# Re-timing of the final blend, the unprocessed-token scaling and the rank steps over the last slots of the Vector and Pool streams

A Trainium2 kernel in raw Bass, reviewed for correctness before it was run.

## The reference

~~~python
import numpy as np
import jax
import jax.numpy as jnp
def _softmax(x, axis=-1):
    return jax.nn.softmax(x, axis=axis)
def _gelu(x):
    return jax.nn.gelu(x, approximate=True)
def _silu(x):
    return jax.nn.silu(x)
def _sigmoid(x):
    return jax.nn.sigmoid(x)
def _layernorm(x, axis=-1, eps=1e-05):
    m = jnp.mean(x, axis=axis, keepdims=True)
    v = jnp.var(x, axis=axis, keepdims=True)
    return (x - m) / jnp.sqrt(v + eps)
def _scatter_add(tgt, idx, src, axis=0):
    return tgt.at[idx].add(src)
def _segment_sum(src, seg, n):
    return jax.ops.segment_sum(src, seg, n)
kernel_name = 'mk_xattn_ffn_d1_seqx_r4_ac5f2b'
def setup_inputs(seed: int=0):
    np.random.seed(seed)
    _w = jnp.asarray
    def _rec_inputs():
        import jax
        import jax.numpy as jnp
        _rk = jax.random.key(seed)
        x = -0.0002928 + 1 * jax.random.normal(jax.random.fold_in(_rk, 1), (128, 128, 256), jnp.float32)
        _lenS = 128 - jax.random.randint(jax.random.fold_in(_rk, 7), (128,), 0, max(1, 128 // 4) + 1, jnp.int32)
        _lenS2 = 128 - jax.random.randint(jax.random.fold_in(_rk, 8), (128,), 0, max(1, 128 // 4) + 1, jnp.int32)
        _ctx_1024P = jax.random.normal(jax.random.fold_in(_rk, 11), (128, 16, 256), jnp.float32)
        _ctx_1024c = jax.random.dirichlet(jax.random.fold_in(_rk, 511), 0.3 * jnp.ones((16,), jnp.float32), (128, 128))
        _ctx_1024t = jnp.einsum('bsk,bkd->bsd', _ctx_1024c, _ctx_1024P)
        _ctx_1024t = _ctx_1024t * jax.lax.rsqrt(jnp.mean(jnp.square(_ctx_1024t)) + 1e-12) * 0.953939
        ctx_1024 = -1.39393e-06 + 0.999914 * (_ctx_1024t + 0.3 * jax.random.normal(jax.random.fold_in(_rk, 611), (128, 128, 256), jnp.float32))
        return (x, ctx_1024)
    x, ctx_1024 = _rec_inputs()
    def _L0_xattn_setup():
        import jax, jax.numpy as jnp
        import numpy as np
        import math
        B, T, E, H = (2, 512, 256, 16)
        D = E // H
        key = jax.random.key(seed)
        ks = jax.random.split(key, 8)
        s = 1.0 / math.sqrt(E)
        return {'input': jax.random.normal(ks[0], (B, T, E), jnp.float32), 'encoded_features': jax.random.normal(ks[1], (B, T, E), jnp.float32), 'Wq': jax.random.normal(ks[2], (E, E), jnp.float32) * s, 'bq': jnp.zeros((E,), jnp.float32), 'Wkv': jax.random.normal(ks[3], (E, 2 * E), jnp.float32) * s, 'bkv': jnp.zeros((2 * E,), jnp.float32), 'Wo': jax.random.normal(ks[4], (E, E), jnp.float32) * s, 'bo': jnp.zeros((E,), jnp.float32)}
    _L0_xattn_all = _L0_xattn_setup()
    _L0_xattn_in = {k: v for k, v in _L0_xattn_all.items() if k in ('Wq', 'bq', 'Wkv', 'bkv', 'Wo', 'bo')}
    del _L0_xattn_all
    def _L0_ffn_setup():
        import jax, jax.numpy as jnp
        import numpy as np
        CAPACITY_RATIO = 0.75
        key = jax.random.key(seed)
        k1, k2, k3 = jax.random.split(key, 3)
        B, L, D = (4, 2048, 256)
        x = jax.random.normal(k1, (B, L, D), dtype=jnp.float32)
        w_router = jax.random.normal(k2, (D,), dtype=jnp.float32) * 0.02
        w_block = jax.random.normal(k3, (D, D), dtype=jnp.float32) * 0.02
        return {'x': x, 'w_router': w_router, 'w_block': w_block}
    _L0_ffn_all = _L0_ffn_setup()
    _L0_ffn_in = {k: v for k, v in _L0_ffn_all.items() if k in ('w_router', 'w_block')}
    del _L0_ffn_all
    return {'x': x, 'ctx_1024': ctx_1024, 'L0_xattn_Wq': _L0_xattn_in['Wq'], 'L0_xattn_bq': _L0_xattn_in['bq'], 'L0_xattn_Wkv': _L0_xattn_in['Wkv'], 'L0_xattn_bkv': _L0_xattn_in['bkv'], 'L0_xattn_Wo': _L0_xattn_in['Wo'], 'L0_xattn_bo': _L0_xattn_in['bo'], 'L0_ffn_w_router': _L0_ffn_in['w_router'], 'L0_ffn_w_block': _L0_ffn_in['w_block']}
def reference(x, ctx_1024, L0_xattn_Wq, L0_xattn_bq, L0_xattn_Wkv, L0_xattn_bkv, L0_xattn_Wo, L0_xattn_bo, L0_ffn_w_router, L0_ffn_w_block):
    import jax
    import jax.numpy as jnp
    def _L0_xattn_ref(input, encoded_features, Wq, bq, Wkv, bkv, Wo, bo):
        import jax, jax.numpy as jnp
        import numpy as np
        import math
        B, T, E, H = (2, 512, 256, 16)
        D = E // H
        b, tq, _ = input.shape
        tk = encoded_features.shape[1]
        q = (input @ Wq + bq).reshape(b, tq, H, D).transpose(0, 2, 1, 3)
        kv = (encoded_features @ Wkv + bkv).reshape(b, tk, 2, H, D).transpose(2, 0, 3, 1, 4)
        k, v = (kv[0], kv[1])
        scores = jnp.einsum('bhqd,bhkd->bhqk', q, k) / math.sqrt(D)
        attn = jax.nn.softmax(scores, axis=2)
        out = jnp.einsum('bhqk,bhkd->bhqd', attn, v)
        out = out.transpose(0, 2, 1, 3).reshape(b, tq, H * D)
        return out @ Wo + bo
    def _L0_ffn_ref(x, w_router, w_block):
        import jax, jax.numpy as jnp
        import numpy as np
        CAPACITY_RATIO = 0.75
        B, L, D = x.shape
        k = max(1, int(L * CAPACITY_RATIO))
        scores = jnp.einsum('bld,d->bl', x, w_router)
        _, top_idx = jax.lax.top_k(scores, k)
        selected = jnp.take_along_axis(x, top_idx[:, :, None], axis=1)
        processed = jax.nn.gelu(jnp.einsum('bkd,de->bke', selected, w_block))
        batch_idx = jnp.arange(B)[:, None]
        out = x.at[batch_idx, top_idx].set(processed)
        return out
    x = x + _L0_xattn_ref(_layernorm(x, axis=-1), ctx_1024, L0_xattn_Wq, L0_xattn_bq, L0_xattn_Wkv, L0_xattn_bkv, L0_xattn_Wo, L0_xattn_bo)
    x = x + _L0_ffn_ref(_layernorm(x, axis=-1), L0_ffn_w_router, L0_ffn_w_block)
    return x
_drawn_inputs = setup_inputs
def setup_inputs(seed=0):
    import zlib
    import numpy as np
    out = dict(_drawn_inputs(seed))
    spreads = {'L0_xattn_bq': (0.0, 0.1), 'L0_xattn_bkv': (0.0, 0.1), 'L0_xattn_bo': (0.0, 0.1)}
    factors = {}
    for name, (base, spread) in spreads.items():
        noise = np.random.default_rng([zlib.crc32(name.encode()), seed]).standard_normal(out[name].shape)
        drawn = base * np.exp(spread * noise) if base else spread * noise
        out[name] = jnp.asarray(drawn.astype(out[name].dtype))
    for name, factor in factors.items():
        out[name] = (out[name] * factor).astype(out[name].dtype)
    return out
~~~

## The kernel before

This version passed the check below.

Parts that the change does not touch are left out, as marked.

~~~python
import math
from contextlib import ExitStack
import concourse.bass as bass
from concourse import mybir
def cross_attention_routed_ffn(
    nc: bass.Bass,
    x: bass.AP,
    ctx_in: bass.AP,
    w_q: bass.AP,
    b_q: bass.AP,
    w_kv: bass.AP,
    b_kv: bass.AP,
    w_o: bass.AP,
    b_o: bass.AP,
    w_router: bass.AP,
    w_block: bass.AP,
    out: bass.AP,
):
    f32 = mybir.dt.float32
    f32r = mybir.dt.float32r
    ALU = mybir.AluOpType
    ACT = mybir.ActivationFunctionType
    AX = mybir.AxisListType
    B, T, E = x.shape
    H = 16
    D = E // H
    P = 128
    C = E // P
    J = 4
    KEEP = int(T * 0.75)
    DROP = T - KEEP
    EPS = 1e-5
    LOWEST = -3.4028234663852886e38
    SCALE = 1.0 / D ** 0.5
    assert T == P and E == C * P and B % 16 == 0 and DROP % 8 == 0
    GROUP = 8
    R = 16
    CUBIC = 0.044715
    SLOPE = (2.0 / math.pi) ** 0.5
    ZW = E + 2
    TINY = 2.0 ** -126
    ctx = ExitStack()
    with ctx:
        def sb(name, shape, dt=f32):
            return ctx.enter_context(nc.sbuf_tensor(name, shape, dt))
        def sem(name):
            return ctx.enter_context(nc.semaphore(name))
# ... lines 48 to 58 left out
        o_sb = sb("o_sb", [P, 2, E])
        x1_sb = sb("x1_sb", [P, R, E])
        xt_hi = sb("xt_hi", [P, 2, E], f32r)
        xt_lo = sb("xt_lo", [P, 2, E], f32r)
        z_sb = sb("z_sb", [P, R, ZW])
        g_sb = sb("g_sb", [P, 4, E])
        w_hi = {n: sb(f"w_{n}_hi", [P, C, E], f32r) for n in "qkv"}
        w_lo = {n: sb(f"w_{n}_lo", [P, C, E], f32r) for n in "qkv"}
        w_o_sb = sb("w_o_sb", [P, C, E])
        w_z_sb = sb("w_z_sb", [P, C, ZW])
        w_z_hi = sb("w_z_hi", [P, C, ZW], f32r)
        w_z_lo = sb("w_z_lo", [P, C, ZW], f32r)
        bq_sb = sb("bq_sb", [P, C])
        bk_sb = sb("bk_sb", [P, C])
        bv_sb = sb("bv_sb", [P, E])
        bo_sb = sb("bo_sb", [P, E])
        ident = sb("ident", [P, P])
        minus_mean = sb("minus_mean", [P, P])
        minus_half = sb("minus_half", [P, 2])
        head_mask = sb("head_mask", [P, 2])
        bq_even_odd = sb("bq_even_odd", [P, 2, C])
        st1 = sb("st1", [P, R // 2, 6])
        neg_m1 = sb("neg_m1", [P, R])
        ve1 = sb("ve1", [P, R])
        rstd1 = sb("rstd1", [P, R])
        st2 = sb("st2", [P, R // 2, 6])
        st2_one = sb("st2_one", [P, 2, 6])
        ve2 = sb("ve2", [P, R])
        rstd2 = sb("rstd2", [P, R])
        neg_max = sb("neg_max", [P, 4, H])
        sums = sb("sums", [P, 4, C, 2, 2])
        recip = sb("recip", [P, 4, H])
        cand = sb("cand", [GROUP, T])
        top8 = sb("top8", [GROUP, 8])
        keep_row = sb("keep_row", [P, T])
        half_keep = sb("half_keep", [P, 2, GROUP])
        drop_rstd = sb("drop_rstd", [P, 2, GROUP])
        alpha = sb("alpha", [P, 2, GROUP])
        beta = sb("beta", [P, 2, GROUP])
        index_after = sb("index_after", [P, T])
        is_lower = sb("is_lower", [P, 4, T])
        lower = sb("lower", [P, R])
        last_half_keep = sb("last_half_keep", [P, R])
        last_drop_rstd = sb("last_drop_rstd", [P, R])
        last_alpha = sb("last_alpha", [P, R])
        last_beta = sb("last_beta", [P, R])
        count_mean_m2 = "p g (q k) -> p (g q) k"
        mean1 = st1[:, :, :].rearrange(count_mean_m2, q=2)[:, :, 1]
        m2_1 = st1[:, :, :].rearrange(count_mean_m2, q=2)[:, :, 2]
        mean2 = st2[:, :, :].rearrange(count_mean_m2, q=2)[:, :, 1]
        m2_2 = st2[:, :, :].rearrange(count_mean_m2, q=2)[:, :, 2]
        mean_var_one = st2[:, :, :].rearrange(count_mean_m2, q=2)[:, :, 1:3]
        raw = z_sb[:, :, :].rearrange("p b e -> p (b e)")
        raw_w, at = {}, 0
        for n in "qkv":
            raw_w[n] = raw[:, at:at + C * E].rearrange("p (c e) -> p c e", c=C)
            at += C * E
        ps_s = ctx.enter_context(nc.psum_tensor("ps_s", [P, J + 1, C, 2, T], f32))
        ps_t = ctx.enter_context(nc.psum_tensor("ps_t", [P, 512], f32))
        ps_a = ctx.enter_context(nc.psum_tensor("ps_a", [P, 512], f32))
        ps_q = ctx.enter_context(nc.psum_tensor("ps_q", [P, 512], f32))
        ps_attn, ps_v, ps_proj = ps_a[:, 0:E], ps_a[:, E:2 * E], ps_a[:, E:2 * E]
        ps_xt = ps_q[:, 0:E]
        ps_z = ps_t[:, 0:ZW]
        ps_fifth = ps_s[:, J, :, :, :].rearrange("p c q t -> p (c q t)")
        ps_cand, ps_keep, ps_mean = ps_fifth[0:GROUP, 0:T], ps_fifth[:, T:2 * T], ps_a[:, 0:ZW]
        def bank(b, j):
            return J if j == 0 and b % 2 == 1 else j
        def score_bank(j):
            return ps_s[:, j, :, :, :].rearrange("p c q t -> p (c q t)")
        RANKED = B - R
        RANKS_OF_SLOT = {B - 5: (B - 16, B - 15), B - 4: (B - 14, B - 13), B - 3: (B - 12, B - 11, B - 10),
                         B - 2: (B - 9, B - 8), B - 1: (B - 7, B - 6)}
        def ranked_through(s):
            return sum(len(v) for n, v in RANKS_OF_SLOT.items() if n <= s)
        def rank_tile(b):
            for s, batches in RANKS_OF_SLOT.items():
                if b in batches:
                    k = batches.index(b)
                    return score_bank(bank(s - 1, 0))[:, k * T:(k + 1) * T]
            return score_bank(J if b == B - 2 else 0)[:, 0:T]
        def attention_tile(b):
            return score_bank({B - 2: 1, B - 1: J}[b])[:, 0:E] if b >= B - 2 else ps_attn
        def projection_tile(b):
            return {B - 3: ps_q[:, 0:E], B - 1: score_bank(1)[:, 0:E]}.get(b, ps_proj)
        def x1_tile(b):
            return score_bank(3)[:, 0:E] if b in (B - 3, B - 1) else ps_xt
        def product_tile(b):
            return score_bank(2)[:, 0:ZW] if b in (B - 4, B - 2) else ps_z
        def finals_of_slot(s):
            if s <= B - 6:
                return (s - R,)
            return tuple(b for b in (B - 21 + 2 * (s - B + 5), B - 20 + 2 * (s - B + 5)))
        def inputs_bank(b):
            return ps_a if b in (1, 3) else ps_t
        def keys_bank(b):
            return ps_fifth if b == 0 else ps_q
        def stripes(b):
            return (b // 4 + b // 2 % 2) * 128
        def has(b):
            return 0 <= b < B
        def upto(b):
            return min(b + 1, B)
        def pair(b):
            return b % R // 2
        def landed(b):
            return b // R * 16 + 16
        x_in = [sem(f"x_in{i}") for i in range(8)]
        c_in = [sem(f"c_in{i}") for i in range(8)]
        stored = [sem(f"stored{i}") for i in range(8)]
        w_in = {n: sem(f"w_{n}_in") for n in "qkvoz"}
        qk_bias_in, vo_bias_in = sem("qk_bias_in"), sem("vo_bias_in")
        const_ready = sem("const_ready")
        mask_step = sem("mask_step")
        v_pad_zero = sem("v_pad_zero")
        bq_scaled, head_mask_ready, bq_even_odd_ready = sem("bq_scaled"), sem("head_mask_r"), sem("bq_eo_r")
        w_hi_ready = {n: sem(f"w_{n}_hi_ready") for n in "qkv"}
        w_lo_ready = {n: sem(f"w_{n}_lo_ready") for n in "qkv"}
        w_mean_mm, w_z_ready = sem("w_mean_mm"), sem("w_z_ready")
        w_z_hi_ready, w_z_lo_ready = sem("w_z_hi_ready"), sem("w_z_lo_ready")
        st1_ready, ve1_ready, rstd1_ready = sem("st1_r"), sem("ve1_r"), sem("rstd1_r")
        st2_ready, ve2_ready, rstd2_ready = sem("st2_r"), sem("ve2_r"), sem("rstd2_r")
        st2_one_ready, mean_var_one_ready = sem("st2_one_r"), sem("mean_var_one_r")
        xhat_ready = sem("xhat_ready")
        xb_ready = sem("xb_ready")
        t_mm = sem("t_mm")
        t_hi_ready = sem("t_hi_ready")
        t_lo_ready = sem("t_lo_ready")
        q_mm = sem("q_mm")
        q_raw_ready = sem("q_raw_ready")
        q_eo_zero = sem("q_eo_zero")
        q_eo_in = [sem(f"q_eo_in{i}") for i in range(2)]
        k_mm = sem("k_mm")
        k_ready = sem("k_ready")
        s_mm = [sem(f"s_mm{j}") for j in range(J)]
        max_ready = [sem(f"max_ready{j}") for j in range(J)]
        exp_ready = [sem(f"exp_ready{j}") for j in range(J)]
        recip_ready, recip_23_ready = sem("recip_ready"), sem("recip_23_ready")
        v_mm = sem("v_mm")
        v_ready = sem("v_ready")
        v_pad_ready = sem("v_pad_ready")
        a_mm = sem("a_mm")
        o_ready = sem("o_ready")
        o_mm = sem("o_mm")
        x1_ready = sem("x1_ready")
        xt_mm = sem("xt_mm")
        xt_hi_ready = sem("xt_hi_ready")
        xt_ready = sem("xt_ready")
        z_mm = sem("z_mm")
        z_ready = sem("z_ready")
        square_ready = sem("square_ready")
        factor_ready = sem("factor_ready")
        cubic_ready = sem("cubic_ready")
        tanh_ready = sem("tanh_ready")
        gelu_ready, gelu_sum_ready = sem("gelu_ready"), sem("gelu_sum_ready")
        score_mm = sem("score_mm")
        cand_ready = sem("cand_ready")
        top_found = sem("top_found")
        top_dropped = sem("top_dropped")
        keep_row_ready = sem("keep_row_ready")
        keep_mm = sem("keep_mm")
        keep_col_ready = sem("keep_col_ready")
        beta_ready = sem("beta_ready")
        u_ready, u_act_ready = sem("u_ready"), sem("u_act_ready")
        square_act_ready, gelu_dve_ready = sem("square_act_ready"), sem("gelu_dve_ready")
        final_ready = sem("final_ready")
        index_step, index_after_ready = sem("index_step"), sem("index_after_ready")
        z_act_ready = sem("z_act_ready")
        rank_mm, rank_ready = sem("rank_mm"), sem("rank_ready")
        last_drop_ready, last_beta_ready = sem("last_drop_ready"), sem("last_beta_ready")
        block = ctx.enter_context(nc.Block())
        U_ON_ACT = tuple(range(B - 9, B))
        SQUARE_ON_ACT, GELU_ON_DVE, PRODUCT_ON_ACT = B - 5, B - 6, B - 4
        def u_on_act(b):
            return sum(1 for n in U_ON_ACT if n <= b)
        @block.sync
        def _(sp):
            def load_x(b):
                if b % 2 == 0 and has(b):
                    if has(b - R):
                        sp.wait_ge(x1_ready, upto(b + 1 - R))
                    sp.dma_start(x_sb[:, b % R:b % R + 2, :],
                                 x[b:b + 2, :, :].rearrange("b t e -> t b e")).then_inc(x_in[pair(b)], 16)
# ... lines 242 to 290 left out
        def _(pe):
# ... lines 292 to 520 left out
            for s in range(2, B - 1):
                sure = 20 <= s < B - 8
                scores(s)
                transpose_inputs(s + 5, s > 2)
                values(s - 1)
                queries_or_keys(s + 2, 1, sure)
                queries_or_keys(s + 3, 0, sure)
                keep_columns(s - 16)
                candidates(s - 12)
                rank_columns_of_slot(s)
                projection(s - 2, sure)
                pair_ready(s + 1, sure)
                inputs_ready(s + 6)
                block_product(s - 4, sure)
                if sure:
                    scaled_values_ready(s - 1)
                transpose_x1(s - 3, sure)
                router_bank_free(s + 1)
                attention(s - 1, sure)
            scores(B - 1)
            values(B - 2)
# ... lines 542 to 563 left out
        def _(act):
# ... lines 565 to 605 left out
            def gelu_square(b):
# ... lines 607 to 614 left out
                nc.scalar.activation(g_sb[:, b % 4, :], z_sb[:, b % R, 0:E], ACT.Square).then_inc(square_act_ready, 1)
            def unprocessed(b):
                n, r = b - RANKED, b % R
                act.wait_ge(last_beta_ready, n + 1)
                act.wait_ge(xt_mm, upto(b))
                nc.scalar.activation(x1_sb[:, r, :], x1_sb[:, r, :], ACT.Identity, bias=last_beta[:, n:n + 1],
                                     scale=last_alpha[:, n:n + 1]).then_inc(u_act_ready, 1)
            def product_scaled(b):
                act.wait_ge(z_mm, upto(b))
                act.wait_ge(rstd2_ready, upto(b))
# ... lines 625 to 665 left out
            for s in range(2, B):
                sure = 20 <= s < B - 1
                x1_high(s - 4, sure)
                exps(s - 1, 0, halves=(0,))
                attention_copy(s - 2, sure)
                exps(s - 1, 0, halves=(1,))
                gelu_tanh(s - 7)
                inputs_high(s + 5, sure)
                exps(s, 3, sure)
                exps(s, 2)
                exps(s, 1)
# ... lines 677 to 684 left out
            gelu_tanh(B - 6)
            product_scaled(B - 4)
            attention_copy(B - 1)
            gelu_square(B - 4)
            unprocessed(B - 9)
            unprocessed(B - 8)
            gelu_tanh(B - 5)
            unprocessed(B - 7)
            unprocessed(B - 6)
            product_scaled(B - 3)
            x1_high(B - 2)
            x1_high(B - 1)
            gelu_square(B - 3)
            gelu_tanh(B - 4)
            product_scaled(B - 2)
            gelu_square(B - 2)
            unprocessed(B - 5)
            product_scaled(B - 1)
            gelu_square(B - 1)
            gelu_tanh(B - 3)
            unprocessed(B - 4)
            gelu_tanh(B - 2)
            unprocessed(B - 3)
            unprocessed(B - 2)
            gelu_tanh(B - 1)
            unprocessed(B - 1)
        @block.vector
        def _(dve):
# ... lines 713 to 813 left out
            def values_and_bias(b, settled=False):
                if has(b):
# ... lines 816 to 820 left out
                    nc.vector.tensor_tensor(v_sb[:, b % 2, :], ps_v, bv_sb[:, :], ALU.add).then_inc(v_ready, 1)
            def product_scaled(b, settled=False):
                if has(b):
                    dve.wait_ge(z_mm, upto(b))
# ... lines 825 to 836 left out
            def router(b, step):
# ... lines 838 to 858 left out
                elif step == 10:
# ... lines 860 to 863 left out
                    nc.vector.tensor_scalar(half_keep[:, g, :], ps_keep[:, 0:GROUP], 0.5, None, ALU.mult).then_inc(keep_col_ready, 8)
            def final(b, settled=False):
                if has(b):
                    if b in U_ON_ACT:
# ... lines 868 to 870 left out
                    if settled:
                        pass
                    elif b < GELU_ON_DVE:
                        dve.wait_ge(gelu_ready, upto(b))
                    else:
                        dve.wait_ge(gelu_dve_ready, b - GELU_ON_DVE + 1)
                    k, r, n = b % GROUP, b % R, b - RANKED
                    factor = half_keep[:, (b // GROUP) % 2, k:k + 1] if n < 0 else last_half_keep[:, n:n + 1]
                    nc.vector.scalar_tensor_tensor(z_sb[:, r, 0:E], z_sb[:, r, 0:E], factor,
                                                   x1_sb[:, r, :], ALU.mult, ALU.add).then_inc(final_ready, 1)
            def rank(b, through=None):
                n, r = b - RANKED, b % R
                dve.wait_ge(rank_mm, through or n + 1)
                if b == RANKED:
                    dve.wait_ge(index_after_ready, 1)
                if n >= 4:
                    dve.wait_ge(rank_ready, n - 3)
                nc.vector.scalar_tensor_tensor(is_lower[:, n % 4, :], rank_tile(b), z_sb[:, r, E:E + 1], index_after[:, :],
                                               ALU.subtract, ALU.is_lt, accum_out=lower[:, n:n + 1]).then_inc(rank_ready, 1)
            def ranks_of_slot(s):
                for b in RANKS_OF_SLOT.get(s, ()):
                    rank(b, ranked_through(s))
            def last_kept(b, count=1):
                n, r = b - RANKED, b % R
                dve.wait_ge(rank_ready, n + count)
                nc.vector.tensor_scalar(last_half_keep[:, n:n + count], lower[:, n:n + count], DROP - 0.5, 0.5,
                                        ALU.is_ge, ALU.mult)
                nc.vector.scalar_tensor_tensor(last_drop_rstd[:, n:n + count], lower[:, n:n + count], DROP - 0.5,
                                               rstd2[:, r:r + count], ALU.is_lt, ALU.mult).then_inc(last_drop_ready, count)
            def last_scale_and_shift(b, count=1):
                n, r = b - RANKED, b % R
                dve.wait_ge(last_drop_ready, n + count)
                nc.vector.scalar_tensor_tensor(last_beta[:, n:n + count], last_drop_rstd[:, n:n + count], -1.0,
                                               mean2[:, r:r + count], ALU.mult, ALU.mult)
                nc.vector.tensor_scalar(last_alpha[:, n:n + count], last_drop_rstd[:, n:n + count], 1.0, None,
                                        ALU.add).then_inc(last_beta_ready, count)
            def kept_of_slot(s):
                if s in RANKS_OF_SLOT:
                    last_kept(RANKS_OF_SLOT[s][0], len(RANKS_OF_SLOT[s]))
            def scale_and_shift_of_slot(s):
                if s in RANKS_OF_SLOT:
                    last_scale_and_shift(RANKS_OF_SLOT[s][0], len(RANKS_OF_SLOT[s]))
            even_odd_mask()
            stats1_of_pair(0)
            weights_low("q")
            stats1_of_pair(2)
            weights_low("k")
            inputs_low(0)
            inputs_low(1)
            query_bias()
            stats1_of_pair(4)
            inputs_low(2)
            nc.vector.memset(v_pad[:, :, :, :, :], 0.0).then_inc(v_pad_zero, 1)
            keys(0)
            inputs_low(3)
            for j in (3, 2, 1, 0):
                maxima(0, j)
            queries(2)
            weights_low("v")
            inputs_low(4)
            inverse_sums_23(0)
            keys(2)
            stats1_of_pair(6)
            maxima(1, 3)
            maxima(1, 2)
            centre_block_weights()
            inverse_sums_01(0)
            maxima(1, 1)
            inputs_low(5)
            values_and_bias(0)
            maxima(1, 0)
            inputs_low(6)
            inverse_sums_23(1)
            stats1_of_pair(8)
            queries(4)
            for s in range(2, B - 1):
                sure = 20 <= s < B - 1
                x1_low(s - 4)
                if s == 3:
                    block_weights_low()
                router(s - 13, 2)
                router(s - 14, 4)
                router(s - 15, 6)
                router(s - 16, 8)
                maxima(s, 3)
                maxima(s, 2)
                router(s - 16, 9)
                values_and_bias(s - 1, sure)
                inputs_low(s + 5)
                inverse_sums_01(s - 1)
                maxima(s, 1)
                queries(s + 3, sure)
                router(s - 16, 10)
                router(s - 12, 0)
                keys(s + 2, sure)
                residual(s - 2, sure)
                maxima(s, 0)
                ranks_of_slot(s)
                router(s - 12, 1)
                router(s - 13, 3)
                router(s - 14, 5)
                router(s - 15, 7)
                inverse_sums_23(s)
                kept_of_slot(s)
                for b in finals_of_slot(s):
                    final(b, sure and s <= B - 6)
                stats2_of_pair(s - 3)
                scale_and_shift_of_slot(s)
                if s >= 4:
                    stats1_of_pair(s + 10)
                product_scaled(s - 4, sure)
                if s < 4:
                    stats1_of_pair(2 * s + 6)
            x1_low(B - 5)
            maxima(B - 1, 3)
            maxima(B - 1, 2)
            values_and_bias(B - 2)
            inverse_sums_01(B - 2)
            maxima(B - 1, 1)
            residual(B - 3)
            maxima(B - 1, 0)
            ranks_of_slot(B - 1)
            values_and_bias(B - 1)
            inverse_sums_23(B - 1)
            x1_low(B - 4)
            product_scaled(B - 5)
            kept_of_slot(B - 1)
            inverse_sums_01(B - 1)
            scale_and_shift_of_slot(B - 1)
            stats2_of_pair(B - 4)
            x1_low(B - 3)
            for b in range(B - 13, B - 9):
                final(b)
            gelu_product(B - 6)
            rank(B - 5)
            residual(B - 2)
            last_kept(B - 5)
            stats2_of_one(B - 2)
            last_scale_and_shift(B - 5)
            aggregate2_of_one(B - 2)
            final(B - 9)
            residual(B - 1)
            stats2_of_one(B - 1)
            final(B - 8)
            aggregate2_of_one(B - 1)
            rank(B - 4)
            x1_low(B - 2)
            last_kept(B - 4)
            x1_low(B - 1)
            last_scale_and_shift(B - 4)
            final(B - 7)
            gelu_product(B - 5)
            final(B - 6)
            rank(B - 3)
            gelu_product(B - 4)
            last_kept(B - 3)
            final(B - 5)
            last_scale_and_shift(B - 3)
            rank(B - 2)
            gelu_product(B - 3)
            last_kept(B - 2)
            final(B - 4)
            last_scale_and_shift(B - 2)
            rank(B - 1)
            gelu_product(B - 2)
            last_kept(B - 1)
            final(B - 3)
            last_scale_and_shift(B - 1)
            final(B - 2)
            gelu_product(B - 1)
            final(B - 1)
        @block.gpsimd
        def _(pool):
            nc.gpsimd.memset(ident[:, :], 0.0).then_inc(mask_step, 1)
            nc.gpsimd.memset(keep_row[:, :], 0.0).then_inc(mask_step, 1)
            nc.gpsimd.memset(minus_half[:, :], -0.5).then_inc(mask_step, 1)
            nc.gpsimd.memset(w_z_sb[:, :, E + 1:E + 2], 0.0).then_inc(mask_step, 1)
            nc.gpsimd.memset(minus_mean[:, :], -1.0 / E).then_inc(mask_step, 1)
            pool.wait_ge(mask_step, 5)
            nc.gpsimd.affine_select(out=ident[:, :], in_=ident[:, :], compare_op=ALU.not_equal, fill=1.0, base=0,
                                    pattern=[[-1, P]], channel_multiplier=1).then_inc(const_ready, 1)
            nc.gpsimd.memset(q_eo[:, 1, :, :, :, :], 0.0).then_inc(q_eo_zero, 1)
            def mark_later_tokens():
                nc.gpsimd.memset(index_after[:, :], 0.0).then_inc(index_step, 1)
                pool.wait_ge(index_step, 1)
                nc.gpsimd.affine_select(out=index_after[:, :], in_=index_after[:, :], compare_op=ALU.is_ge, fill=TINY, base=0,
                                        pattern=[[-1, P]], channel_multiplier=1).then_inc(index_after_ready, 1)
            def rstd1_of_pair(b):
                if b % 2 == 0 and has(b):
                    r = slice(b % R, b % R + 2)
                    pool.wait_ge(st1_ready, upto(b + 1))
                    nc.gpsimd.tensor_scalar(ve1[:, r], m2_1[:, r], 1.0 / E, EPS, ALU.mult, ALU.add).then_inc(ve1_ready, 2)
                    nc.gpsimd.tensor_scalar(neg_m1[:, r], mean1[:, r], -1.0, None, ALU.mult)
                    pool.wait_ge(ve1_ready, upto(b + 1))
                    nc.gpsimd.tensor_tensor(rstd1[:, r], ve1[:, r], minus_half[:, :], ALU.pow).then_inc(rstd1_ready, 2)
            def normalise(b, settled=False):
                if has(b):
                    r = b % R
                    pool.wait_ge(rstd1_ready, upto(b))
                    if has(b - 4) and not settled:
                        pool.wait_ge(t_mm, upto(b - 4))
                    nc.gpsimd.tensor_scalar(xhat[:, b % 4, :], x_sb[:, r, :], neg_m1[:, r:r + 1], rstd1[:, r:r + 1],
                                            ALU.add, ALU.mult).then_inc(xhat_ready, 1)
            def input_and_bias(b):
                if has(b):
                    pool.wait_ge(xhat_ready, upto(b))
                    if b == 0:
                        pool.wait_ge(vo_bias_in, 32)
                    nc.gpsimd.tensor_tensor(x_sb[:, b % R, :], x_sb[:, b % R, :], bo_sb[:, :],
                                            ALU.add).then_inc(xb_ready, 1)
            def values_over_sums(b, settled=False):
                if has(b):
                    pool.wait_ge(recip_ready, upto(b))
                    if not settled:
                        pool.wait_ge(v_ready, upto(b))
                    if has(b - 2) and not settled:
                        pool.wait_ge(a_mm, upto(b - 2))
                    nc.gpsimd.tensor_tensor(v_pad[:, b % 2, :, 0:3:2, :],
                                            v_sb[:, b % 2, :].rearrange("p (g q d) -> p g q d", q=2, d=D),
                                            recip[:, b % 4, :].rearrange("p (g q a) -> p g q a", q=2, a=1)
                                            .to_broadcast([P, H // 2, 2, D]),
                                            ALU.mult).then_inc(v_pad_ready, 1)
            def rstd2_of_pair(b):
# ... lines 1094 to 1101 left out
                nc.gpsimd.tensor_scalar(ve2[:, b % R:b % R + 1], m2_2[:, b % R:b % R + 1], 1.0, EPS,
                                        ALU.mult, ALU.add).then_inc(ve2_ready, 1)
                pool.wait_ge(ve2_ready, upto(b))
                nc.gpsimd.tensor_tensor(rstd2[:, b % R:b % R + 1], ve2[:, b % R:b % R + 1], minus_half[:, 0:1],
                                        ALU.pow).then_inc(rstd2_ready, 1)
            def gelu_square(b, settled=False):
                if has(b):
                    pool.wait_ge(z_ready, upto(b))
                    if has(b - 4) and not settled:
                        pool.wait_ge(gelu_ready, upto(b - 4))
                    nc.gpsimd.tensor_tensor(g_sb[:, b % 4, :], z_sb[:, b % R, 0:E], z_sb[:, b % R, 0:E],
                                            ALU.mult).then_inc(square_ready, 1)
            def gelu_factor(b):
                if has(b):
                    if b < SQUARE_ON_ACT:
                        pool.wait_ge(square_ready, upto(b))
                    else:
                        pool.wait_ge(square_act_ready, b - SQUARE_ON_ACT + 1)
                    nc.gpsimd.tensor_scalar(g_sb[:, b % 4, :], g_sb[:, b % 4, :], CUBIC, 1.0,
                                            ALU.mult, ALU.add).then_inc(factor_ready, 1)
            def gelu_cubic(b):
                if has(b):
                    pool.wait_ge(factor_ready, upto(b))
                    nc.gpsimd.tensor_tensor(g_sb[:, b % 4, :], g_sb[:, b % 4, :], z_sb[:, b % R, 0:E],
                                            ALU.mult).then_inc(cubic_ready, 1)
            def gelu_sum(b):
                if has(b):
                    pool.wait_ge(tanh_ready, upto(b))
                    nc.gpsimd.tensor_scalar(g_sb[:, b % 4, :], g_sb[:, b % 4, :], 1.0, 1.0,
                                            ALU.add, ALU.mult).then_inc(gelu_sum_ready, 1)
            def gelu_product(b):
                if has(b):
                    pool.wait_ge(gelu_sum_ready, upto(b))
                    nc.gpsimd.tensor_tensor(z_sb[:, b % R, 0:E], g_sb[:, b % 4, :], z_sb[:, b % R, 0:E],
                                            ALU.mult).then_inc(gelu_ready, 1)
            def scale_and_shift(b):
                if b % GROUP == 0 and has(b) and b < RANKED:
                    g, r = (b // GROUP) % 2, b % R
                    pool.wait_ge(keep_col_ready, upto(b + 7))
                    nc.gpsimd.tensor_tensor(beta[:, g, :], drop_rstd[:, g, :], mean2[:, r:r + GROUP], ALU.mult)
                    nc.gpsimd.tensor_scalar(alpha[:, g, :], drop_rstd[:, g, :], -1.0, 1.0, ALU.mult, ALU.add).then_inc(beta_ready, 8)
            def unprocessed(b, settled=False):
                if has(b):
                    g, k, r, n = (b // GROUP) % 2, b % GROUP, b % R, b - RANKED
                    if n < 0:
                        pool.wait_ge(beta_ready, upto(b))
                        scale, shift = alpha[:, g, k:k + 1], beta[:, g, k:k + 1]
                    else:
                        pool.wait_ge(last_beta_ready, n + 1)
                        scale, shift = last_alpha[:, n:n + 1], last_beta[:, n:n + 1]
                    if not settled:
                        pool.wait_ge(xt_mm, upto(b))
                    nc.gpsimd.tensor_scalar(x1_sb[:, r, :], x1_sb[:, r, :], scale, shift,
                                            ALU.mult, ALU.add).then_inc(u_ready, 1)
            rstd1_of_pair(0)
            normalise(0)
            normalise(1)
            rstd1_of_pair(2)
            normalise(2)
            normalise(3)
            rstd1_of_pair(4)
            normalise(4)
            normalise(5)
            input_and_bias(0)
            input_and_bias(1)
            rstd1_of_pair(6)
            normalise(6)
            normalise(7)
            input_and_bias(2)
            input_and_bias(3)
            pool.wait_ge(v_pad_zero, 1)
            values_over_sums(0)
            rstd1_of_pair(8)
            for s in range(2, 4):
                values_over_sums(s - 1)
                normalise(s + 6)
                input_and_bias(2 * s)
                input_and_bias(2 * s + 1)
                rstd1_of_pair(2 * s + 6)
            normalise(10)
            for s in range(4, B):
                sure = 20 <= s < B - 1
                normalise(s + 7, sure)
                rstd1_of_pair(s + 9)
                rstd2_of_pair(s - 4)
                gelu_square(s - 5, sure)
                values_over_sums(s - 1, sure)
                scale_and_shift(s - 16)
                if s == B - 20:
                    mark_later_tokens()
                for b in finals_of_slot(s):
                    unprocessed(b, sure and s <= B - 6)
                gelu_factor(s - 5)
                gelu_sum(s - 7)
                input_and_bias(s + 4)
                gelu_cubic(s - 5)
                gelu_product(s - 7)
            unprocessed(B - 11)
            unprocessed(B - 10)
            values_over_sums(B - 1)
            rstd2_of_pair(B - 4)
            gelu_sum(B - 7)
            gelu_product(B - 7)
            gelu_factor(B - 5)
            gelu_cubic(B - 5)
            rstd2_of_one(B - 2)
            gelu_factor(B - 4)
            gelu_cubic(B - 4)
            rstd2_of_one(B - 1)
            gelu_factor(B - 3)
            gelu_cubic(B - 3)
            gelu_factor(B - 2)
            gelu_cubic(B - 2)
            gelu_factor(B - 1)
            gelu_cubic(B - 1)
_INS = ["x", "ctx_1024", "L0_xattn_Wq", "L0_xattn_bq", "L0_xattn_Wkv", "L0_xattn_bkv", "L0_xattn_Wo", "L0_xattn_bo",
        "L0_ffn_w_router", "L0_ffn_w_block"]
def kernel(**inputs):
    import numpy as _np
    import concourse.bacc as _bacc
    from concourse import mybir as _mybir
    from concourse.bass_utils import run_bass_kernel_spmd as _run
    nc = _bacc.Bacc("TRN2", target_bir_lowering=False, num_devices=1)
    arrays, args = {}, []
    for name in _INS:
        a = _np.ascontiguousarray(inputs[name])
        arrays[f"in_{name}"] = a
        args.append(nc.dram_tensor(f"in_{name}", a.shape, _mybir.dt.from_np(a.dtype), kind="ExternalInput").ap())
    shape = inputs["x"].shape
    args.append(nc.dram_tensor("out", shape, _mybir.dt.float32, kind="ExternalOutput").ap())
    cross_attention_routed_ffn(nc, *args)
    r = _run(nc, [arrays], core_ids=[0])
    return r.results[0]["out"]
~~~

## The change

The change smooths the end of the pipeline. Pool scales the unprocessed rows of the odd batches 109 to 117 earlier, so that the Vector engine finds them ready when it blends them. On the Vector engine the two blends of a late slot are split, and one of them is moved up between the softmax steps. The rank comparisons now come before the residual, and the keep factors and shifts of the last slot are produced sooner. The arithmetic is the same; the order in two engine streams changes, and so does the `settled` argument of `product_scaled`.

~~~diff
--- before.py
+++ after.py
@@ -145,11 +145,17 @@
             return score_bank(3)[:, 0:E] if b in (B - 3, B - 1) else ps_xt
         def product_tile(b):
             return score_bank(2)[:, 0:ZW] if b in (B - 4, B - 2) else ps_z
         def finals_of_slot(s):
+            if s <= B - 5:
+                return (s - R,)
+            return (B - 20 + 2 * (s - B + 4), B - 19 + 2 * (s - B + 4))
+        def unprocessed_of_slot(s):
             if s <= B - 6:
                 return (s - R,)
-            return tuple(b for b in (B - 21 + 2 * (s - B + 5), B - 20 + 2 * (s - B + 5)))
+            if s == B - 5:
+                return (B - 21, B - 20, B - 19)
+            return (B - 18 + 2 * (s - B + 4), B - 17 + 2 * (s - B + 4))
         def inputs_bank(b):
             return ps_a if b in (1, 3) else ps_t
         def keys_bank(b):
             return ps_fifth if b == 0 else ps_q
@@ -957,51 +963,55 @@
                 router(s - 16, 9)
                 values_and_bias(s - 1, sure)
                 inputs_low(s + 5)
                 inverse_sums_01(s - 1)
+                if s >= B - 4:
+                    final(finals_of_slot(s)[0])
                 maxima(s, 1)
                 queries(s + 3, sure)
                 router(s - 16, 10)
                 router(s - 12, 0)
                 keys(s + 2, sure)
+                ranks_of_slot(s)
                 residual(s - 2, sure)
                 maxima(s, 0)
-                ranks_of_slot(s)
                 router(s - 12, 1)
                 router(s - 13, 3)
                 router(s - 14, 5)
                 router(s - 15, 7)
                 inverse_sums_23(s)
                 kept_of_slot(s)
-                for b in finals_of_slot(s):
-                    final(b, sure and s <= B - 6)
+                final(finals_of_slot(s)[-1], sure and s <= B - 6)
+                scale_and_shift_of_slot(s)
                 stats2_of_pair(s - 3)
-                scale_and_shift_of_slot(s)
                 if s >= 4:
                     stats1_of_pair(s + 10)
-                product_scaled(s - 4, sure)
+                product_scaled(s - 4, sure and s < B - 4)
                 if s < 4:
                     stats1_of_pair(2 * s + 6)
             x1_low(B - 5)
             maxima(B - 1, 3)
             maxima(B - 1, 2)
             values_and_bias(B - 2)
             inverse_sums_01(B - 2)
+            final(B - 14)
             maxima(B - 1, 1)
+            ranks_of_slot(B - 1)
             residual(B - 3)
             maxima(B - 1, 0)
-            ranks_of_slot(B - 1)
             values_and_bias(B - 1)
             inverse_sums_23(B - 1)
+            kept_of_slot(B - 1)
+            product_scaled(B - 5)
+            scale_and_shift_of_slot(B - 1)
             x1_low(B - 4)
-            product_scaled(B - 5)
-            kept_of_slot(B - 1)
+            final(B - 13)
+            final(B - 12)
             inverse_sums_01(B - 1)
-            scale_and_shift_of_slot(B - 1)
             stats2_of_pair(B - 4)
             x1_low(B - 3)
-            for b in range(B - 13, B - 9):
-                final(b)
+            final(B - 11)
+            final(B - 10)
             gelu_product(B - 6)
             rank(B - 5)
             residual(B - 2)
             last_kept(B - 5)
@@ -1188,16 +1198,15 @@
                 values_over_sums(s - 1, sure)
                 scale_and_shift(s - 16)
                 if s == B - 20:
                     mark_later_tokens()
-                for b in finals_of_slot(s):
+                for b in unprocessed_of_slot(s):
                     unprocessed(b, sure and s <= B - 6)
                 gelu_factor(s - 5)
                 gelu_sum(s - 7)
                 input_and_bias(s + 4)
                 gelu_cubic(s - 5)
                 gelu_product(s - 7)
-            unprocessed(B - 11)
             unprocessed(B - 10)
             values_over_sums(B - 1)
             rstd2_of_pair(B - 4)
             gelu_sum(B - 7)
~~~

## The check

The check is the build for the chip, then a run in the instruction-level simulator with its race detector on. The run must end, and the outputs must be finite and agree with the reference within bounds. The ways it can end:

A. it passes
B. a data race: two accesses to the same memory (SBUF, PSUM or DRAM) that nothing orders, a PSUM bank conflict among them
C. a semaphore race: a wait that different increments can meet, or an increment or clear that is not ordered with a wait and can change what the wait sees
D. deadlock or hang: instructions wait on each other for ever, whether the build finds the cycle, the simulator stops, or the run times out
E. NaN or inf turns up in an output or on the way
F. wrong values: finite, but they differ from the reference by more than the check allows
G. a read of memory that was never written or still holds another tile's data, or an access out of bounds
H. the build refuses the kernel: no space, an operand or instruction that the hardware rules do not allow, or a check of the builder such as low-precision accumulation
I. the chip stops the program with an error

## The review, before the run

B = 128, R = 16, RANKED = 112. No operand, shape or formula changes, so the risks are coverage, deadlock, and waits dropped by `settled` whose justification has moved.

**Coverage.**
- Vector: slots up to 123 give `final(s-16)`, ending at 107. Slots 124, 125 and 126 give (108,109), (110,111) and (112,113). The tail gives 114, 115, 116, 117, 118 and then the untouched 119 to 127. Each batch appears once and in order, so `final_ready` counts stay true.
- Pool: slots up to 122 end at 106. Slot 123 gives 107 to 109, then (110,111), (112,113), (114,115), (116,117), and 118 after the loop. `u_ready` reaches 119, and batches from 119 use `u_act_ready`.
- The odd batch of each pair from 107 to 113 is blended in the same slot as before, so pair stores move little.

**Deadlock, Pool against Vector.**
- `unprocessed(112)` in Pool slot 125 needs `last_beta_ready` from Vector slot 123. Batches 114 and 115 in slot 126 need Vector slot 124. Batches 116 and 117 in slot 127 need Vector slot 125. All are earlier slots.
- `final(112)` early in Vector slot 126 needs Pool slot 125. Pool slot 125 is behind `values_over_sums(124)`, which needs `inverse_sums_01(124)` from Vector slot 125.
- `final(116)` now precedes `inverse_sums_01(B - 1)`. It needs Pool slot 127, which waits on `recip` for 126 only. `values_over_sums(B - 1)` comes after `unprocessed(118)`. No cycle.

**Ranks before residual and `maxima(s, 0)`.**
- On PE, `rank_columns_of_slot(s)` precedes `projection(s - 2, sure)`, so the new Vector order matches PE.
- The rank tile lies in the j=0 bank of s-1, freed by `exps(s-1, 0)`, which needs the maxima of slot s-1.
- Reading it earlier only helps `scores(s + 1)`.
- In the tail, `ranks_of_slot(B - 1)` now precedes `residual(B - 3)`. This would hang only if the omitted PE tail put `transpose_x1(B-4)`, which shares `ps_q` with that projection, before the rank columns. The loop's order suggests it does not.

**Dropped waits.**
- `product_scaled(s-4, settled)` plausibly leaned on the same slot's `final`, which proved that Pool had passed `rstd2_of_pair(s-4)` in that slot. In slot 124 `final(109)` proves only Pool slot 123, while rstd2 of 120 is made in Pool slot 124. `sure and s < B - 4` restores the waits exactly there. Slot 123 is still covered, because 119 belongs to Pool slot 122.
- `last_kept` waits only on `rank_ready` but reads `rstd2`. For 119–120 and 121–122 the stream has already passed the now unsettled `product_scaled(120)` and `(122)`.
- `gelu_square(120, sure)` in Pool slot 125 reuses `g_sb[0]` from `gelu_product(116)` in slot 123. In slot 124 `gelu_factor(119)` waits `square_ready` from `gelu_square(119)`, issued after that product, so the reuse stays ordered.
- `values_over_sums(s-1, sure)` still follows `recip_ready`, which comes after `values_and_bias(s-1)`.
- `v_sb` and `recip` reuse: slot 125's values need Pool's slot 123 step, which comes before `unprocessed(109)`. The remaining slots have at least that margin.

**Buffers in flight.**
- `residual(124)` in slot 126 overwrites `x1_sb[12]`, read by `final(108)` in slot 124. The chain from `inverse_sums_01(124)` through `v_pad`, attention and `o_mm(124)` orders them. `residual(125)` to `(127)` follow finals 109 to 111.
- `half_keep` and `beta` for 104–111 have no later writer, since `router` and `scale_and_shift` are limited by `b < RANKED`.
- `stats2_of_pair` in slot s writes other `st2` columns than `scale_and_shift_of_slot(s)` reads (8 and 9 against 0 and 1 at s = 123), so that swap is harmless.
- In the tail `product_scaled(B - 5)` precedes `x1_low(B - 4)`. Of the `x1_low` steps its block product needs only `x1_low(B - 5)`, done at the top of the tail.

**Least trust:** the omitted PE tail around `rank_columns_of_slot(B - 1)`, followed by any omitted wait that leaned on a late `final`. An omitted sync-queue use of `finals_of_slot` would also matter, but none is visible.

A 0.81, B 0.06, C 0.01, D 0.07, E 0.01, F 0.02, G 0.01, H 0.005, I 0.005.

Forecast: A.

## The result

The version passed the check.

## An earlier try

An earlier version of this change failed with a data race:

~~~text
RaceCondition: Single-core race (core 0)
READ(rstd2) without proper synchronization with prior op WRITE(rstd2) which is Pool instruction #1436, but this READ is only synchronized with Pool instructions through #1429.
Prior Instruction I-20906 :  PL TensorTensor out=[dt.float32@rstd2_set+8:[[16, 128], [1, 2]]] in=[dt.float32@ve2_set+8:[[16, 128], [1, 2]], dt.float32@minus_half_set:[[2, 128], [1, 2]]] op=AluOpType.pow  update:S[rstd2_r]+=2
Current Instruction I-17799 : DVE TensorScalarPtr wait:S[stored4]>=112 out=[dt.float32@z_sb_set+2064:[[4128, 128], [1, 258]]] in=[dt.float32@ps_t_set:[[512, 128], [1, 258]], dt.float32@rstd2_set+8:[[16, 128], [1, 1]]] op0=AluOpType.mult reverse0=False op1=AluOpType.bypass reverse1=False apply_transpose=False is_tensor_scalar_addr=False is_scalar_tensor_tensor=False is_tensor_tensor_scan=False negate_second_output=False  update:S[z_ready]++1
~~~

From that version to this one:

~~~diff
--- before.py
+++ after.py
@@ -979,19 +979,19 @@
                 router(s - 14, 5)
                 router(s - 15, 7)
                 inverse_sums_23(s)
                 kept_of_slot(s)
                 final(finals_of_slot(s)[-1], sure and s <= B - 6)
                 scale_and_shift_of_slot(s)
                 stats2_of_pair(s - 3)
                 if s >= 4:
                     stats1_of_pair(s + 10)
-                product_scaled(s - 4, sure)
+                product_scaled(s - 4, sure and s < B - 4)
                 if s < 4:
                     stats1_of_pair(2 * s + 6)
             x1_low(B - 5)
             maxima(B - 1, 3)
             maxima(B - 1, 2)
             values_and_bias(B - 2)
             inverse_sums_01(B - 2)
             final(B - 14)
             maxima(B - 1, 1)
~~~

## Which parts matter

Each of these was run through the same check:

- the change without its part at lines 961 to 961 (from `maxima(s, 1)`) of the kernel before: deadlocked ("DeadlockException: Deadlock detected! / simulate(): machine quiescent with 5 timeline(s) still parked — deadlock: /   core 0 I-1056: parked on SemWait { wait: SyncWait { sync_type: semaphore, id: 211, ant_name: Some("final_ready"), wait_mode: sem_ge_imm, wait_value: Some(126), wait_reg: None }, receive_overhead_ns: 0 }")
- the change without its part at lines 966 to 968 (from `residual(s - 2, sure)`) of the kernel before: passed the check

## Why

The pass rests on three things: counts stay complete, no wait points backwards, and the one dropped wait whose cover had moved was put back.

**The dropped wait on `rstd2` (decided by the earlier try).** In the kernel before, Pool slot 124 ran `rstd2_of_pair(120)` and then `unprocessed(109)` and `unprocessed(110)`. Vector slot 124 ran `final(109)` and `final(110)` before `product_scaled(120, sure)`. Having seen Pool reach `unprocessed(110)`, Vector knew that `rstd2` for 120 was written, so the settled form was safe.

The change moves `unprocessed(109)` into Pool slot 123. The last blend of Vector slot 124 is now `final(109)`, which proves only that Pool has come as far as `unprocessed(109)` in its slot 123.

The race report fits this. The output `z_sb_set+2064` is row 8 (8 × 258), batch 120 in slot 124. The read was ordered only through Pool #1429, while the write is #1436.

After `unprocessed(109)` Pool issues `gelu_factor(118)`, `gelu_sum(116)`, `input_and_bias(127)`, `gelu_cubic(118)` and `gelu_product(116)`. If the pair form has two steps like the visible `rstd2_of_one`, the `pow` is the seventh after it, exactly the gap. The body of `rstd2_of_pair` is left out, so that count is an inference.

The repair is `product_scaled(s - 4, sure and s < B - 4)`, and it is the only difference between the racing version and this one. It makes slots 124 to 126 unsettled. Slot 123 may stay settled: `rstd2` for 119 comes from Pool slot 122, and `final(107)` follows `unprocessed(107)` of Pool slot 123.

`last_kept` also reads `rstd2` and has no wait on it. For 119–120 and 121–122 the Vector stream has already passed `product_scaled(120)` and `product_scaled(122)`, both now unsettled.

**Counts (decided by a run with a part left out).** Finals are 0 to 107 through slot 123, two each in slots 124 to 126 (108 to 113), and 114 to 127 in the tail: 128. Without the early `final(finals_of_slot(s)[0])`, batches 108, 110 and 112 are never blended. By count `final_ready` stops at 108 + 3 + 14 = 125, and the simulator reported a wait for 126 parked. That is a missing increment, not a cycle. The report does not name the waiting engine.

**Pool against Vector.**
- `unprocessed(112)`, (114) and (116) sit in Pool slots 125, 126 and 127. Their `last_beta_ready` counts come from Vector slots 123, 124 and 125.
- In the tail, `final(116)` precedes `inverse_sums_01(B - 1)`. Pool reaches `unprocessed(116)` after `values_over_sums(126)`, and `values_over_sums(B - 1)` comes later, after `unprocessed(118)`. So `final(116)` does not wait on a Pool step that is itself behind `inverse_sums_01(B - 1)`.
- Had `unprocessed(118)` been placed after `values_over_sums(B - 1)` and `final(118)` before `inverse_sums_01(B - 1)`, the two would wait on each other (not run).

**Rank order.** The version that keeps `ranks_of_slot(s)` after `maxima(s, 0)` in the loop also passed. Both orders therefore pass the check there.

**Not settled.** The tail moves were not run apart, and the tail of the tensor engine is left out. Only the pass of the whole shows that `ranks_of_slot(B - 1)` before `residual(B - 3)` is safe. No run shows whether the change saves time.

## On a chip

Slot 123 still skips the wait on `rstd2` and relies on the completion of a later Pool instruction. The Trainium skill's GPSIMD Engine Reference says an instruction completes when its own reads and writes are done on all eight cores. Nothing shown says in so many words that this also proves an earlier Pool instruction's data has landed, and nothing shown is a run on a chip.

## The review in hindsight

The forecast was right. The deciding step was "In slot 124 `final(109)` proves only Pool slot 123, while rstd2 of 120 is made in Pool slot 124." The earlier try raced on exactly that read of `rstd2`, in the instruction that writes batch 120's row of `z_sb`, and its instruction numbers agree. The review also saw that the added `s < B - 4` begins at the first slot that loses its cover, and that slot 123 keeps it.

The coverage paragraph was the second support. It listed 108 to 113 in slots 124 to 126, and the run without the early blend deadlocked on `final_ready` as that count implies.

The argument that the new rank position "matches PE" is sound. The run with the old position shows only that the loop passes without the move; it does not replace that argument for the new position. The doubt about the tail rested on left-out lines and was rightly kept small.

## What to carry to other kernels

When an instruction on one engine moves to an earlier slot, list every wait elsewhere that was dropped because that instruction used to come after something. The instruction's own semaphore can still count correctly and yet prove less about the producer engine's progress. When one loop is split into two call sites, sum the increments over all trips and the tail and compare them with the largest wait: in the run without the early blend, three missing blends leave `final_ready` at 125 by count, against a parked wait for 126.
